# Power-of-two value scales taken from the exponent bits of column sums, with earlier evacuation of the q tile in the attention steps

A Trainium2 kernel in raw Bass, reviewed for correctness before it was run.

## The reference

~~~python
import numpy as np
import jax
import jax.numpy as jnp
def _softmax(x, axis=-1):
    return jax.nn.softmax(x, axis=axis)
def _gelu(x):
    return jax.nn.gelu(x, approximate=True)
def _silu(x):
    return jax.nn.silu(x)
def _sigmoid(x):
    return jax.nn.sigmoid(x)
def _layernorm(x, axis=-1, eps=1e-05):
    m = jnp.mean(x, axis=axis, keepdims=True)
    v = jnp.var(x, axis=axis, keepdims=True)
    return (x - m) / jnp.sqrt(v + eps)
def _scatter_add(tgt, idx, src, axis=0):
    return tgt.at[idx].add(src)
def _segment_sum(src, seg, n):
    return jax.ops.segment_sum(src, seg, n)
kernel_name = 'mk_gnn_resnorm_d1_gnn_r8_9e3543'
def setup_inputs(seed: int=0):
    np.random.seed(seed)
    _w = jnp.asarray
    def _rec_inputs():
        import jax
        import jax.numpy as jnp
        _gk = jax.random.key(seed)
        x = -0.0005963 + 1.001 * jax.random.normal(jax.random.fold_in(_gk, 1), (384, 1024), jnp.float32)
        src = jax.random.randint(jax.random.fold_in(_gk, 2), (6144,), 0, 384, jnp.int32)
        dst = jax.random.randint(jax.random.fold_in(_gk, 3), (6144,), 0, 384, jnp.int32)
        _o = jnp.argsort(dst, stable=True)
        src = src[_o]
        dst = dst[_o]
        edge_type_5 = jax.random.randint(jax.random.fold_in(_gk, 12), (6144,), 0, 5, jnp.int32)
        return (x, src, dst, edge_type_5)
    x, src, dst, edge_type_5 = _rec_inputs()
    def _L0_gnn_setup():
        import jax, jax.numpy as jnp
        import numpy as np
        N = 384
        E = 12288
        IN_F = 1024
        OUT_F = 1024
        H = 16
        D = OUT_F // H
        NUM_ETYPES = 4
        def _build_mask(edge_index, edge_type, edge_type_weights, dtype):
            src, dst = (edge_index[0], edge_index[1])
            w = jax.nn.softplus(edge_type_weights)
            mask = jnp.full((N, N), -jnp.inf, dtype=dtype)
            mask = mask.at[src, dst].set(w[edge_type - 1])
            diag = jnp.diagonal(mask)
            idx = jnp.arange(N)
            mask = mask.at[idx, idx].set(jnp.where(jnp.isneginf(diag), w[3], diag))
            return mask
        key = jax.random.key(seed)
        ks = jax.random.split(key, 20)
        p = lambda k, shape: jax.random.normal(k, shape, dtype=jnp.float32) * 0.02
        return {'x': jax.random.normal(ks[0], (N, IN_F), dtype=jnp.float32), 'edge_index': jax.random.randint(ks[1], (2, E), 0, N), 'edge_type': jax.random.randint(ks[2], (E,), 1, NUM_ETYPES + 1), 'edge_type_weights': jnp.ones((NUM_ETYPES,), jnp.float32) + 0.1 * jax.random.normal(ks[3], (NUM_ETYPES,), dtype=jnp.float32), 'wq': p(ks[4], (OUT_F, IN_F)), 'bq': p(ks[5], (OUT_F,)), 'wk': p(ks[6], (OUT_F, IN_F)), 'bk': p(ks[7], (OUT_F,)), 'wv': p(ks[8], (OUT_F, IN_F)), 'bv': p(ks[9], (OUT_F,)), 'wiq': p(ks[10], (OUT_F, OUT_F)), 'biq': p(ks[11], (OUT_F,)), 'wik': p(ks[12], (OUT_F, OUT_F)), 'bik': p(ks[13], (OUT_F,)), 'wiv': p(ks[14], (OUT_F, OUT_F)), 'biv': p(ks[15], (OUT_F,)), 'wo': p(ks[16], (OUT_F, OUT_F)), 'bo': p(ks[17], (OUT_F,))}
    _L0_gnn_all = _L0_gnn_setup()
    _L0_gnn_in = {k: v for k, v in _L0_gnn_all.items() if k in ('edge_type_weights', 'wq', 'bq', 'wk', 'bk', 'wv', 'bv', 'wiq', 'biq', 'wik', 'bik', 'wiv', 'biv', 'wo', 'bo')}
    del _L0_gnn_all
    return {'x': x, 'src': src, 'dst': dst, 'edge_type_5': edge_type_5, 'L0_gnn_edge_type_weights': _L0_gnn_in['edge_type_weights'], 'L0_gnn_wq': _L0_gnn_in['wq'], 'L0_gnn_bq': _L0_gnn_in['bq'], 'L0_gnn_wk': _L0_gnn_in['wk'], 'L0_gnn_bk': _L0_gnn_in['bk'], 'L0_gnn_wv': _L0_gnn_in['wv'], 'L0_gnn_bv': _L0_gnn_in['bv'], 'L0_gnn_wiq': _L0_gnn_in['wiq'], 'L0_gnn_biq': _L0_gnn_in['biq'], 'L0_gnn_wik': _L0_gnn_in['wik'], 'L0_gnn_bik': _L0_gnn_in['bik'], 'L0_gnn_wiv': _L0_gnn_in['wiv'], 'L0_gnn_biv': _L0_gnn_in['biv'], 'L0_gnn_wo': _L0_gnn_in['wo'], 'L0_gnn_bo': _L0_gnn_in['bo']}
def reference(x, src, dst, edge_type_5, L0_gnn_edge_type_weights, L0_gnn_wq, L0_gnn_bq, L0_gnn_wk, L0_gnn_bk, L0_gnn_wv, L0_gnn_bv, L0_gnn_wiq, L0_gnn_biq, L0_gnn_wik, L0_gnn_bik, L0_gnn_wiv, L0_gnn_biv, L0_gnn_wo, L0_gnn_bo):
    import jax
    import jax.numpy as jnp
    def _L0_gnn_ref(x, edge_index, edge_type, edge_type_weights, wq, bq, wk, bk, wv, bv, wiq, biq, wik, bik, wiv, biv, wo, bo):
        import jax, jax.numpy as jnp
        import numpy as np
        N = 384
        E = 12288
        IN_F = 1024
        OUT_F = 1024
        H = 16
        D = OUT_F // H
        NUM_ETYPES = 4
        def _build_mask(edge_index, edge_type, edge_type_weights, dtype):
            src, dst = (edge_index[0], edge_index[1])
            w = jax.nn.softplus(edge_type_weights)
            mask = jnp.full((N, N), -jnp.inf, dtype=dtype)
            mask = mask.at[src, dst].set(w[edge_type - 1])
            diag = jnp.diagonal(mask)
            idx = jnp.arange(N)
            mask = mask.at[idx, idx].set(jnp.where(jnp.isneginf(diag), w[3], diag))
            return mask
        q = x @ wq.T + bq
        k = x @ wk.T + bk
        v = x @ wv.T + bv
        q2 = (q @ wiq.T + biq).reshape(N, H, D).transpose(1, 0, 2)
        k2 = (k @ wik.T + bik).reshape(N, H, D).transpose(1, 0, 2)
        v2 = (v @ wiv.T + biv).reshape(N, H, D).transpose(1, 0, 2)
        mask = _build_mask(edge_index, edge_type, edge_type_weights, x.dtype)
        scale = 1.0 / np.sqrt(D).astype(np.float32)
        scores = jnp.einsum('hnd,hmd->hnm', q2, k2) * scale + mask[None]
        attn = jax.nn.softmax(scores, axis=-1)
        out = jnp.einsum('hnm,hmd->hnd', attn, v2)
        out = out.transpose(1, 0, 2).reshape(N, OUT_F)
        return out @ wo.T + bo
    edge_index = jnp.stack([src, dst])
    x = _layernorm(x + _L0_gnn_ref(x, edge_index, edge_type_5, L0_gnn_edge_type_weights, L0_gnn_wq, L0_gnn_bq, L0_gnn_wk, L0_gnn_bk, L0_gnn_wv, L0_gnn_bv, L0_gnn_wiq, L0_gnn_biq, L0_gnn_wik, L0_gnn_bik, L0_gnn_wiv, L0_gnn_biv, L0_gnn_wo, L0_gnn_bo), axis=-1)
    return x
_drawn_inputs = setup_inputs
def setup_inputs(seed=0):
    import zlib
    import numpy as np
    out = dict(_drawn_inputs(seed))
    spreads = {}
    factors = {'L0_gnn_edge_type_weights': 28.539,
     'L0_gnn_wq': 5.221,
     'L0_gnn_bq': 8.0,
     'L0_gnn_wk': 5.217,
     'L0_gnn_bk': 64.0,
     'L0_gnn_bv': 7.157,
     'L0_gnn_wiq': 5.218,
     'L0_gnn_biq': 8.0,
     'L0_gnn_wik': 5.209,
     'L0_gnn_bik': 64.0,
     'L0_gnn_biv': 4.508,
     'L0_gnn_bo': 2.875}
    for name, (base, spread) in spreads.items():
        noise = np.random.default_rng([zlib.crc32(name.encode()), seed]).standard_normal(out[name].shape)
        drawn = base * np.exp(spread * noise) if base else spread * noise
        out[name] = jnp.asarray(drawn.astype(out[name].dtype))
    for name, factor in factors.items():
        out[name] = (out[name] * factor).astype(out[name].dtype)
    return out
~~~

## The kernel before

This version passed the check below.

Parts that the change does not touch are left out, as marked.

~~~python
from contextlib import ExitStack
import concourse.bass as bass
import numpy as np
from concourse import mybir
F32 = mybir.dt.float32
F32R = mybir.dt.float32r
BF16 = mybir.dt.bfloat16
FP16 = mybir.dt.float16
I32 = mybir.dt.int32
ACT = mybir.ActivationFunctionType
ALU = mybir.AluOpType
AX_X = mybir.AxisListType.X
ds = bass.ds
P = 128
N = 384
NT = N // P
F = 1024
KT = F // P
HEADS = 16
D = F // HEADS
PAIRS = HEADS // 2
HALF = 512
ETYPES = 4
LN_EPS = 1e-5
E = 6144
CHUNKS = E // P
GC = 8
GROUPS = CHUNKS // GC
GE = GC * P
WC = 4
WINDOWS = CHUNKS // WC
BEYOND = float(1 << 18)
RING = 4
L1_TILES = 3 * KT
IV_TILE = L1_TILES
PAIR_TILE = IV_TILE + KT
WO_TILE = PAIR_TILE + 2 * PAIRS
TILES = WO_TILE + KT
LAST_TILES = TILES - RING
SCORE_PLACE = 3
VALUE_PLACE = 3
LEAD = 2
POOL_TILE = PAIR_TILE + LEAD
FIRST_TILES = 2
WARM_UP = 9
START = N + FIRST_TILES * P
HALVES = (slice(0, HALF), slice(HALF, F))
V2_PIECES = [[(2 * n + h, HALVES[h]) for h in range(2)] for n in range(NT)]
OUT_PIECES = [[(6, HALVES[0]), (7, HALVES[1])], [(4, HALVES[0]), (1, HALVES[1])],
              [(3, HALVES[0]), (5, slice(HALF, F - HALF // 2)), (2, slice(F - HALF // 2, F))]]
NEG = -3.0e38
UP = float(1 << 15)
FULL = float(1 << 15)
LEAST = 1e-25
SCALE = 1.0 / 8.0
def gnn_layer(nc, start, x_rows, weights, bias_cols, bias_rows, edge_weights, edge_cols, edge_rows,
              key_rows, mask_cells, out):
    with ExitStack() as ctx:
        def sb(name, shape, dt):
            return ctx.enter_context(nc.sbuf_tensor(name, shape, dt))
        def sem(name):
            return ctx.enter_context(nc.semaphore(name))
        x_hi, x_lo = sb("x_hi", [P, KT, N], F32R), sb("x_lo", [P, KT, N], F32R)
        att_hi, att_lo = x_hi, x_lo
        h_hi, h_lo = sb("h_hi", [P, L1_TILES, N], F32R), sb("h_lo", [P, L1_TILES, N], F32R)
        V0 = 2 * KT
        q_hi, k_hi = h_hi[:, V0:V0 + 2, :], h_hi[:, V0 + 2:V0 + 4, :]
        q_lo, k_lo = h_lo[:, V0:V0 + 2, :], h_lo[:, V0 + 2:V0 + 4, :]
        w_raw = sb("w_raw", [P, RING, F], F32)
        w_hi, w_lo = sb("w_hi", [P, RING, F], F32R), sb("w_lo", [P, RING, F], F32R)
        shared = sb("shared", [P, NT * F + 2 * NT * N], F32)
        v2_flat = shared[:, 0:NT * F]
        v2 = v2_flat.rearrange("p (n f) -> p n f", n=NT)
        vp = sb("vp", [P, 2, 2, NT, P], FP16)
        v_scale = sb("v_scale", [P, F], F32)
        back = sb("back", [P, KT], F32)
        ones = sb("ones", [P, P], BF16)
        probs_flat = shared[:, NT * F:NT * F + 2 * NT * N]
        probs = probs_flat.rearrange("p (a n) -> p a n", n=N)
        mask = sb("mask", [P, NT, N], F32)
        ident = sb("ident", [P, P], F32)
        res = sb("res", [P, NT, F], F32)
        scratch = sb("scratch", [P, 3 * 2 * NT * N // 2], F32)
        tables, used = [], 0
        for width in (F, P, 3 * CHUNKS, 2 * P, P, CHUNKS, CHUNKS, CHUNKS, 5 * CHUNKS, CHUNKS):
            tables.append(scratch[:, used:used + width])
            used += width
        row, zeros, ec_flat, er_flat, er_key_flat, key, cell_flat, cell_value, one_value_flat, n_later = tables
        ec = ec_flat.bitcast(I32).rearrange("p (a c) -> p a c", a=3)
        er = er_flat[0:CHUNKS, :].bitcast(I32).rearrange("c (a e) -> c a e", a=2)
        er_key = er_key_flat[0:CHUNKS, :]
        cell = cell_flat.bitcast(I32)
        one_value = one_value_flat.rearrange("p (v c) -> p v c", v=5)
        planes = [scratch[:, NT * N * i:NT * N * (i + 1)].bitcast(FP16) for i in range(3)]
        plane_hi = planes[0].rearrange("p (h b n) -> p h b n", h=2, b=NT)
        turned_hi, turned_lo = (p.rearrange("p (h b m q) -> p h b m q", h=2, b=NT, m=NT) for p in planes[1:])
        bcol = sb("bcol", [P, L1_TILES + 2 * PAIRS], F32)
        neg_max, row_sum, row_inv = (sb(n, [P, 2 * NT], F32) for n in ("neg_max", "row_sum", "row_inv"))
        downs = sb("downs", [P, NT], F32)
        stats = sb("stats", [P, NT, 18], F32)
        mean_var = sb("mean_var", [P, NT, 2], F32)
        std = sb("std", [P, NT], F32)
        rstd, shift = sb("rstd", [P, NT], F32), sb("shift", [P, NT], F32)
        h_hi_flat, h_lo_flat = (h[:, :, :].rearrange("p b n -> p (b n)") for h in (h_hi, h_lo))
        plane_lo_odd = sb("plane_lo_odd", [P, NT, N], FP16)
        plane_lo = [probs_flat[:, 0:NT * N // 2].bitcast(FP16).rearrange("p (b n) -> p b n", b=NT), plane_lo_odd]
        v_size = [probs_flat[:, F:F + HALF].bitcast(BF16), probs_flat[:, F + HALF:2 * F].bitcast(BF16),
                  plane_lo_odd[:, :, :].rearrange("p b n -> p (b n)")[:, 0:F].bitcast(BF16)]
        def w_part(t, s, cols):
# ... lines 110 to 116 left out
            return start_raw(k)[:, 0:N]
        def first_raw(k):
            return start_raw(k)[:, N:START].rearrange("p (t c) -> p t c", t=FIRST_TILES)
        def first_part(w, k):
            return w[:, 0:FIRST_TILES, k * P:(k + 1) * P]
        keyb = probs_flat[:, 0:2 * GE].rearrange("p (s e) -> p s e", s=2)
        bo_row = probs_flat[:, 0:F]
        res_flat = res[:, :, :].rearrange("p a b -> p (a b)")
        later = res_flat[:, 0:WC * P // 2].bitcast(BF16)
        unread = res_flat[:, GE:2 * GE].bitcast(mybir.dt.uint8).rearrange("p (s e) -> p s e", s=8)
        ew, ew_abs, ew_exp, ew_ln, ew_pos, soft = (
            sb(n, [P, ETYPES], F32) for n in ("ew", "ew_abs", "ew_exp", "ew_ln", "ew_pos", "soft"))
        bank = [ctx.enter_context(nc.psum_tensor(f"bank{i}", [P, HALF], F32)) for i in range(8)]
        acc = bank[6:8]
        size_bank = bank[4:6]
        layer_acc = bank[4:8]
        score_bank = bank[0:6]
        ROW_TILES = (0, 2, 4, 1, 3, 5)
        att_bank = bank[0]
        def v_pair(a):
            return v2[:, :, ds(a * P, P)]
        def v_part(par, z):
            return vp[:, par, z, :, :]
        raw_loaded = [sem(f"raw_loaded{s}") for s in range(RING)]
        start_loaded = [sem(f"start_loaded{k}") for k in range(KT)]
        small_loaded = sem("small_loaded")
        edges_loaded = sem("edges_loaded")
        scratch_stored = sem("scratch_stored")
        table_made, table_filled = sem("table_made"), sem("table_filled")
        values_ready = sem("values_ready")
        cells_ready, cells_stored = sem("cells_ready"), sem("cells_stored")
# ... lines 148 to 166 left out
        sizes_made, sums_done, sums_read = sem("sizes_made"), sem("sums_done"), sem("sums_read")
        scales_made, back_made = sem("scales_made"), sem("back_made")
        v_scaled, vp_hi_done, vp_hi_seen, vp_done = (
            sem(n) for n in ("v_scaled", "vp_hi_done", "vp_hi_seen", "vp_done"))
# ... lines 171 to 187 left out
        def _(sp):
# ... lines 189 to 261 left out
            for n in range(NT):
                for h, half in enumerate(HALVES):
                    if n < NT - 1:
                        sp.wait_ge(out_act, 2 * n + h + 1)
                    else:
                        sp.wait_ge((out_dve, out_act)[h], (1, 2 * n + 1)[h])
                    sp.dma_start(out[n * P:(n + 1) * P, half], res[:, n, half]).then_inc(stored, 16)
            sp.wait_ge(stored, 16 * 2 * NT)
        @block.gpsimd
        def _(pool):
            nc.gpsimd.memset(later[:, :], 1.0).then_inc(pool_step, 1)
            nc.gpsimd.memset(ident[:, :], 0.0).then_inc(pool_step, 1)
            pool.wait_ge(pool_step, 2)
            nc.gpsimd.affine_select(out=later[:, :], in_=later[:, :], compare_op=ALU.is_gt, fill=0.0, base=0,
# ... lines 276 to 314 left out
            def step(j, par):
# ... lines 316 to 324 left out
                elif isinstance(j, int) and j == 1:
                    pool.wait_ge(scales_made, 1)
                    scale_values(0)
                    scale_values(1)
# ... lines 329 to 353 left out
        def _(act):
# ... lines 355 to 371 left out
            def third_high(h):
                act.wait_ge((third_half_loaded, raw_loaded[FIRST_TILES])[h], 16)
                nc.scalar.activation(w_hi[:, FIRST_TILES, HALVES[h]], w_raw[:, FIRST_TILES, HALVES[h]], ACT.Copy)\
                    .then_inc((third_half_hi, w_hi_done)[h], 1)
            for k in range(KT):
# ... lines 377 to 385 left out
            def group(g, first=False):
                for s in range(RING):
                    t = RING * g + s
                    if not (first and s == 0):
                        high_part(t + LEAD, (s + LEAD) % RING, g + 1 + (s + LEAD) // RING)
                    act.wait_ge(tile_done, t + 1)
# ... lines 392 to 396 left out
            for t in range(IV_TILE, PAIR_TILE):
                split(t + LEAD, (t + LEAD) % RING, (t + LEAD) // RING + 1)
                if t == IV_TILE + RING:
                    nc.scalar.activation(ew_abs[:, 0:1], zeros[:, 0:1], ACT.Exp)
            def evacuate(t, u, slot, which):
                act.wait_ge(tile_done, t + 1)
                nc.scalar.activation((q_hi, k_hi)[which][:, slot, :], acc[which][:, 0:N],
                                     ACT.Identity, bias=bcol[:, ds(u, 1)]).then_inc(pair_hi, 1)
            def att_high(a):
                act.wait_ge(pv_done, NT * a + NT)
                nc.scalar.activation(att_hi[:, ds(a, 1), :].rearrange("p a n -> p (a n)"), att_bank[:, 0:N],
                                     ACT.Copy, scale=back[:, ds(a, 1)]).then_inc(att_hi_done, 1)
            def size(n):
                act.wait_ge(v2_ready, 2 * n + 2)
                nc.scalar.activation(v_size[n], v2[:, n, :], ACT.Abs).then_inc(sizes_made, 1)
            def v_high(a, par):
                act.wait_ge(v_scaled, a + 1)
                nc.scalar.activation(v_part(par, 0), v_pair(a), ACT.Copy).then_inc(vp_hi_done, 1)
            def exps(a, places):
                for place in places:
                    act.wait_ge(masked, 2 * NT * a + (place + 1))
                    nc.scalar.activation(probs[:, place, :], probs[:, place, :], ACT.Exp,
                                         bias=neg_max[:, place:place + 1], scale=-1.0,
                                         accum_out=row_sum[:, place:place + 1]).then_inc(exp_done, 1)
            def high_planes(a, places):
                for place in places:
                    h, b = divmod(place, NT)
                    if b == 0:
                        if not (isinstance(a, int) and a == 0):
                            act.wait_ge(turned_hi_landed[h], 16 * a)
                        act.wait_ge(inv_ready, 2 * a + (h + 1))
                    nc.scalar.activation(plane_hi[:, h, b, :], probs[:, place, :], ACT.Copy,
                                         scale=row_inv[:, place:place + 1]).then_inc(plane_hi_done, 1)
            def softmax(a, q_tile=None, k_tile=None):
                exps(a, range(0, 4))
                if q_tile is not None:
                    evacuate(*q_tile)
                exps(a, (4,))
                high_planes(a, range(0, 2))
                exps(a, (5,))
                high_planes(a, range(2, 4))
                if k_tile is not None:
                    evacuate(*k_tile)
                high_planes(a, range(4, 6))
            def step(j, par, first=0):
                t = PAIR_TILE + 2 * j
                a = j - 1
                s0 = (2 * par + LEAD) % RING
                raws = (t + LEAD) // RING + 1 if isinstance(j, int) else first
                attend = not (isinstance(j, int) and j < 1)
                more = not (isinstance(j, int) and j < 2)
                if not attend:
                    size(0)
                if isinstance(j, int) and j == 2:
                    act.wait_ge(back_made, 1)
                    v_high(0, 0)
                split(t + LEAD, s0, raws)
                if not attend:
                    for n in range(1, NT):
                        size(n)
                if more:
                    v_high(a, 1 - par)
                split(t + LEAD + 1, s0 + 1, raws)
                q_tile = (t, L1_TILES + 2 * j, par, 0)
                k_tile = (t + 1, L1_TILES + 1 + 2 * j, par, 1)
                if not attend:
                    evacuate(*q_tile)
                    evacuate(*k_tile)
                elif not more:
                    softmax(a, q_tile, k_tile)
                elif isinstance(j, int) and j == 2:
                    softmax(a, q_tile)
                    evacuate(*k_tile)
                    att_high(j - 2)
                else:
                    softmax(a)
                    evacuate(*q_tile)
                    att_high(j - 2)
                    evacuate(*k_tile)
            for j in range(4):
                step(j, j % 2)
            with act.Fori(2, PAIRS // 2) as jj:
                step(2 * jj, 0, first=jj + (PAIR_TILE + LEAD) // RING + 1)
                step(2 * jj + 1, 1, first=jj + (PAIR_TILE + 2 + LEAD) // RING + 1)
            a = PAIRS - 1
            split(WO_TILE + 2, 2, (WO_TILE + 2) // RING + 1)
            v_high(a, 1)
            split(WO_TILE + 3, 3, (WO_TILE + 3) // RING + 1)
            softmax(a)
            att_high(a - 1)
            act.wait_ge(tile_done, WO_TILE)
            for i in range(RING):
                high_part(LAST_TILES + i, i, LAST_TILES // RING + 1)
            att_high(a)
            for n in range(NT):
# ... lines 492 to 494 left out
                act.wait_ge(rstd_ready, n + 1)
                for half in HALVES if n < NT - 1 else HALVES[1:]:
                    nc.scalar.activation(res[:, n, half], res[:, n, half], ACT.Identity, bias=shift[:, n:n + 1],
                                         scale=rstd[:, n:n + 1]).then_inc(out_act, 1)
        @block.vector
        def _(dve):
            steps = [0, 0]
            def then_settle(ins):
                steps[1] += 1
                ins.then_inc(dve_step, 1)
                dve.wait_ge(dve_step, steps[0] + steps[1])
            def new_part(before):
                steps[0], steps[1] = before, 0
            nc.vector.memset(zeros[:, :], 0.0).then_inc(consts_dve, 1)
            nc.vector.memset(mask[:, :, :], NEG).then_inc(acc_free, 2)
            nc.vector.memset(downs[:, :], 1.0 / UP)
            nc.vector.memset(ones[:, :], 1.0)
            def low_part(t, s):
                dve.wait_ge(w_hi_done, t + 1)
                cols = slice(0, F)
                hi, lo = w_part(t, s, cols)
                nc.vector.tensor_tensor(lo, w_raw[:, s, cols], hi.bitcast(F32), ALU.subtract)\
                    .then_inc(w_lo_dve, 1)
            def start_low(k):
                dve.wait_ge(*((first_hi, k + 1) if k < KT - 1 else (w_hi_done, FIRST_TILES)))
                nc.vector.tensor_tensor(first_part(w_lo, k), first_raw(k), first_part(w_hi, k).bitcast(F32),
                                        ALU.subtract)\
                    .then_inc(*((first_lo, 1) if k < KT - 1 else (w_lo_dve, FIRST_TILES)))
                dve.wait_ge(x_hi_done, k + 1)
                nc.vector.tensor_tensor(x_lo[:, k, :], x_raw(k), x_hi[:, k, :].bitcast(F32),
                                        ALU.subtract).then_inc(x_lo_done, 1)
            def third_low(h):
                dve.wait_ge((third_half_hi, w_hi_done)[h], (1, FIRST_TILES + 1)[h])
                nc.vector.tensor_tensor(w_lo[:, FIRST_TILES, HALVES[h]], w_raw[:, FIRST_TILES, HALVES[h]],
                                        w_hi[:, FIRST_TILES, HALVES[h]].bitcast(F32), ALU.subtract)\
                    .then_inc((third_half_lo, w_lo_dve)[h], 1)
            for k in range(KT):
# ... lines 532 to 534 left out
            dve.wait_ge(edges_loaded, 32)
            nc.vector.scalar_tensor_tensor(out=er_key[:, :], in0=er[:, 0, :], scalar=float(N), in1=er[:, 1, :],
                                           op0=ALU.mult, op1=ALU.add).then_inc(edge_prep, 1)
            dve.wait_ge(consts, 2)
            then_settle(nc.vector.scalar_tensor_tensor(out=key[:, :], in0=ec[:, 0, :], scalar=float(N),
                                                       in1=ec[:, 1, :], op0=ALU.mult, op1=ALU.add))
            def value_table():
                then_settle(nc.vector.tensor_scalar(ew_pos[:, :], ew[:, :], 0.0, None, ALU.max))
                dve.wait_ge(softplus_ln, 1)
                then_settle(nc.vector.tensor_tensor(soft[:, :], ew_ln[:, :], ew_pos[:, :], ALU.add))
                then_settle(nc.vector.tensor_scalar(soft[:, :], soft[:, :], 1.0 / SCALE, None, ALU.mult))
                for t in range(NT):
                    block_t = mask[:, t, t * P:(t + 1) * P]
                    ins = nc.vector.tensor_scalar(block_t, ident[:, :], 0.0, NEG, ALU.is_equal, ALU.mult)
                then_settle(ins)
                for t in range(NT):
                    block_t = mask[:, t, t * P:(t + 1) * P]
                    ins = nc.vector.scalar_tensor_tensor(out=block_t, in0=ident[:, :],
                                                         scalar=soft[:, ETYPES - 1:ETYPES], in1=block_t,
                                                         op0=ALU.mult, op1=ALU.add)
                ins.then_inc(table_made, 1)
                for c in range(ETYPES + 1):
                    w = (c - 1) % ETYPES
                    ins = nc.vector.tensor_scalar(one_value[:, c, :], ec[:, 2, :], float(c), soft[:, w:w + 1],
                                                  ALU.is_equal, ALU.mult)
                then_settle(ins)
                nc.vector.reduce_sum(cell_value[:, :], one_value[:, :, :].rearrange("p v c -> p c v"), axis=AX_X)\
                    .then_inc(values_ready, 1)
            def count_later(g, slot, chunks):
                for c in chunks:
                    n = P * (WC - c % WC)
                    nc.vector.scalar_tensor_tensor(
                        out=unread[:, c, 0:n],
                        in0=keyb[:, slot, P * c:P * c + n].rearrange("p a e -> p (a e)"),
                        scalar=key[:, ds(GC * g + c, 1)], in1=later[:, 0:n],
                        op0=ALU.is_equal, op1=ALU.mult, accum_out=n_later[:, ds(GC * g + c, 1)]).then_inc(dve_step, 1)
                    steps[1] += 1
            def choose_cells(g):
                mine = ds(GC * g, GC)
                dve.wait_ge(dve_step, steps[0] + steps[1])
                nc.vector.scalar_tensor_tensor(out=cell[:, mine], in0=n_later[:, mine], scalar=BEYOND,
                                               in1=key[:, mine], op0=ALU.mult, op1=ALU.add)\
                    .then_inc(cells_ready, 1)
            def evacuate(t, s):
                dve.wait_ge(acc_hi, t + 1)
                nc.vector.scalar_tensor_tensor(
# ... lines 581 to 585 left out
            def group(g, slot):
                t = RING * g
                for s in range(RING):
# ... lines 589 to 591 left out
                    count_later(g, slot, range(2 * s, 2 * s + 1))
                    evacuate(t + s, s)
                    count_later(g, slot, range(2 * s + 1, 2 * s + 2))
                choose_cells(g)
            evacuate(0, 0)
            low_part(FIRST_TILES + 1, FIRST_TILES + 1)
            evacuate(1, 1)
            low_part(FIRST_TILES + LEAD, 0)
            evacuate(FIRST_TILES, FIRST_TILES)
            value_table()
            low_part(FIRST_TILES + 1 + LEAD, 1)
            evacuate(FIRST_TILES + 1, FIRST_TILES + 1)
            dve.wait_ge(rows_loaded, 16)
            count_later(0, ds(0, 1), range(GC))
            choose_cells(0)
            before = steps[1]
            STEPS_PER_GROUP = GC
# ... lines 609 to 618 left out
            for n in range(NT):
                for h in range(2):
                    if 2 * n + h < 5:
                        dve.wait_ge(v2_acc, 2 * n + h + 1)
                    else:
                        dve.wait_ge(tile_done, PAIR_TILE)
                    nc.vector.tensor_tensor(v2[:, n, h * HALF:(h + 1) * HALF], bank[2 * n + h][:, :],
                                            row[:, h * HALF:(h + 1) * HALF], ALU.add).then_inc(v2_ready, 1)
            def evacuate_pair(u, slot, which):
                dve.wait_ge(pair_hi, (u - L1_TILES) + 1)
                nc.vector.scalar_tensor_tensor(
                    out=(q_lo, k_lo)[which][:, slot, :], in0=acc[which][:, 0:N], scalar=bcol[:, ds(u, 1)],
                    in1=(q_hi, k_hi)[which][:, slot, :].bitcast(F32),
                    op0=ALU.add, op1=ALU.subtract).then_inc(acc_free, 1)
            def value_sums():
                dve.wait_ge(sums_done, 1)
                for k in range(KT):
                    col = k * P % HALF
                    ins = nc.vector.scalar_tensor_tensor(
                        out=v_scale[:, k * P:(k + 1) * P], in0=size_bank[k * P // HALF][:, col:col + P],
                        scalar=LEAST, in1=ident[:, :], op0=ALU.max, op1=ALU.mult, accum_out=back[:, k:k + 1])
                then_settle(ins)
                nc.vector.tensor_scalar(back[:, :], back[:, :], 1.0 / (FULL * UP), None, ALU.mult)\
                    .then_inc(back_made, 1)
                for h, half in enumerate(HALVES):
                    ins = nc.vector.tensor_scalar(v_scale[:, half], size_bank[h][:, :], LEAST, 1.0 / FULL, ALU.max,
                                                  ALU.mult)
                ins.then_inc(sums_read, 1)
            def value_scales():
                dve.wait_ge(sums_read, 1)
                nc.vector.reciprocal(v_scale[:, :], v_scale[:, :]).then_inc(scales_made, 1)
            def att_low(a):
                dve.wait_ge(att_hi_done, a + 1)
                att = ds(a, 1)
                nc.vector.scalar_tensor_tensor(
                    out=att_lo[:, att, :].rearrange("p a n -> p (a n)"), in0=att_bank[:, 0:N], scalar=back[:, att],
                    in1=att_hi[:, att, :].rearrange("p a n -> p (a n)").bitcast(F32),
                    op0=ALU.mult, op1=ALU.subtract).then_inc(att_lo_done, 1)
            def mask_scores(a, place):
                i = ROW_TILES[place]
                if place == 0 and not (isinstance(a, int) and a == 0):
                    dve.wait_ge(turned_lo_landed[0], 16 * a)
                if place == NT and not (isinstance(a, int) and a == 0):
                    dve.wait_ge(plane_lo_done, 2 * NT * a)
                dve.wait_ge(scores_ready, 2 * NT * a + (i + 1))
                dve.sem_inc(scores_seen, 1)
                nc.vector.tensor_tensor_reduce(out=probs[:, place, :], in0=score_bank[i][:, 0:N],
                                               in1=mask[:, i // 2, :], scale=-SCALE, scalar=3.0e38, op0=ALU.add,
                                               op1=ALU.min, accum_out=neg_max[:, place:place + 1]).then_inc(masked, 1)
            def invert(a, h):
                dve.wait_ge(exp_done, 2 * NT * a + NT * (h + 1))
                cols = slice(NT * h, NT * (h + 1))
                then_settle(nc.vector.tensor_tensor(row_inv[:, cols], row_sum[:, cols], downs[:, :], ALU.mult))
                then_settle(nc.vector.reciprocal(row_inv[:, cols], row_inv[:, cols]))
                dve.sem_inc(inv_ready, 1)
            def low_planes(a, places):
                for place in places:
                    h, b = divmod(place, NT)
                    if b and not h:
                        dve.wait_ge(plane_lo_done, 2 * NT * a + place)
                    if place == NT and not (isinstance(a, int) and a == 0):
                        dve.wait_ge(turned_lo_landed[1], 16 * a)
                    dve.wait_ge(plane_hi_done, 2 * NT * a + (place + 1))
                    nc.vector.scalar_tensor_tensor(out=plane_lo[h][:, b, :], in0=probs[:, place, :],
                                                   scalar=row_inv[:, place:place + 1], in1=plane_hi[:, h, b, :],
                                                   op0=ALU.mult, op1=ALU.subtract).then_inc(plane_lo_done, 1)
            def attention(a, q_tile=None, k_tile=None):
                if isinstance(a, int) and a == 0:
                    dve.wait_ge(mask_loaded, 16)
                    dve.wait_ge(res_ready, NT)
                for place in range(5):
                    mask_scores(a, place)
                invert(a, 0)
                mask_scores(a, 5)
                if q_tile is not None:
                    evacuate_pair(*q_tile)
                low_planes(a, (0, 1))
                invert(a, 1)
                low_planes(a, range(2, 4))
                if k_tile is not None:
                    evacuate_pair(*k_tile)
                low_planes(a, range(4, 6))
            def step(j, par):
                t = PAIR_TILE + 2 * j
                a = j - 1
                more = not (isinstance(j, int) and j < 2)
                q_tile = (L1_TILES + 2 * j, par, 0)
                k_tile = (L1_TILES + 1 + 2 * j, par, 1)
                if isinstance(j, int) and j < 1:
                    evacuate_pair(*q_tile)
                    value_sums()
                    evacuate_pair(*k_tile)
                    value_scales()
                elif not more:
                    attention(a, q_tile, k_tile)
                elif isinstance(j, int) and j == 2:
                    attention(a, q_tile)
                    evacuate_pair(*k_tile)
                    att_low(j - 2)
                else:
                    attention(a)
                    evacuate_pair(*q_tile)
                    att_low(j - 2)
                    evacuate_pair(*k_tile)
            SOFTMAX_STEPS = 4
            for j in range(4):
                step(j, j % 2)
            before = steps[0] + steps[1]
            with dve.Fori(2, PAIRS // 2) as jj:
                new_part(2 * SOFTMAX_STEPS * jj + (before - 4 * SOFTMAX_STEPS))
                step(2 * jj, 0)
                step(2 * jj + 1, 1)
                assert steps[1] == 2 * SOFTMAX_STEPS
            new_part(before + 2 * SOFTMAX_STEPS * (PAIRS // 2 - 2))
            a = PAIRS - 1
            attention(a)
            for pair in (a - 1, a):
                att_low(pair)
            for n in range(NT):
                for i, (b, cols) in enumerate(OUT_PIECES[n]):
                    part = res[:, n, cols]
                    dve.wait_ge(y_ready, 2 * n + i + 1)
                    then_settle(nc.vector.tensor_tensor(part, bank[b][:, 0:cols.stop - cols.start], part, ALU.add))
                    ins = nc.vector.bn_stats(stats[:, n, 6 * i:6 * i + 6], part)
                then_settle(ins)
                nc.vector.bn_aggr(mean_var[:, n, :], stats[:, n, 0:6 * i + 6]).then_inc(var_ready, 1)
                dve.wait_ge(std_ready, n + 1)
                then_settle(nc.vector.reciprocal(rstd[:, n:n + 1], std[:, n:n + 1]))
                nc.vector.scalar_tensor_tensor(out=shift[:, n:n + 1], in0=mean_var[:, n, 0:1], scalar=-1.0,
                                               in1=rstd[:, n:n + 1], op0=ALU.mult, op1=ALU.mult)\
                    .then_inc(rstd_ready, 1)
            left = res[:, n, HALVES[0]]
            nc.vector.tensor_scalar(left, left, mean_var[:, n, 0:1], rstd[:, n:n + 1],
                                    ALU.subtract, ALU.mult).then_inc(out_dve, 1)
        @block.tensor
        def _(pe):
            def tile_ready(t, pair_tile=False):
                if pair_tile and not (isinstance(t, int) and t < POOL_TILE):
                    pe.wait_ge(w_lo_pool, t + 1 - POOL_TILE)
                else:
# ... lines 759 to 764 left out
            def by_nodes(pieces, t, left_hi, left_lo, start, stop):
                last = []
                for i, (left, which) in enumerate(((left_hi, 0), (left_hi, 1), (left_lo, 0))):
                    for b, cols in pieces:
                        ins = pe.matmul(bank[b][:, 0:cols.stop - cols.start], left,
# ... lines 770 to 825 left out
            def scores(a, par):
                pe.wait_ge(pair_hi, 2 * a + 2)
                pe.wait_ge(acc_free, L1_TILES + 3 + 2 * a)
                for b in range(NT):
                    q = slice(b * P, (b + 1) * P)
                    for left, right in ((q_hi, k_hi), (q_lo, k_hi), (q_hi, k_lo)):
                        if b == 0 and right is k_lo:
                            pe.wait_ge(acc_free, L1_TILES + 4 + 2 * a)
                        for h in range(2):
                            here = slice(h * D, (h + 1) * D)
                            ins = pe.matmul(score_bank[2 * b + h][:, 0:N], left[here, par, q], right[here, par, :],
                                            start=(left is q_hi and right is k_hi), stop=(right is k_lo))
                            if right is k_lo:
                                ins.then_inc(scores_ready, 1)
            def values(a, par):
# ... lines 841 to 850 left out
                                            vp[:, par, z, m, rows], turned[:, h, :, m, :],
                                            start=(start and m == 0), stop=(stop and m == NT - 1))
                        if stop:
                            ins.then_inc(pv_done, 1)
                for h in range(2):
                    pe.wait_ge(turned_hi_landed[h], 16 * a + 16)
                for z in range(2):
                    products(turned_hi, z, start=(z == 0))
                for h in range(2):
                    pe.wait_ge(turned_lo_landed[h], 16 * a + 16)
                products(turned_lo, 0, stop=True)
            def sum_sizes():
                pe.wait_ge(sizes_made, NT)
                for n in range(NT):
                    for b, half in zip(size_bank, HALVES):
                        ins = pe.matmul(b[:, :], ones[:, :], v_size[n][:, half], start=(n == 0), stop=(n == NT - 1))
                ins.then_inc(sums_done, 1)
            def step(j, par):
                start = isinstance(j, int) and j < 1
                more = not (isinstance(j, int) and j < 2)
                a = j - 1
                t = PAIR_TILE + 2 * j
                for which in range(2):
                    tile_ready(t + which, pair_tile=True)
                    pe.wait_ge(acc_free, L1_TILES + 2 * j + (which + 1))
                    for k in range(KT):
                        ins = by_outputs(acc[which][:, 0:N], 2 * par + which, k, h_hi[:, which * KT + k, :],
                                         h_lo[:, which * KT + k, :])
                        if k == KT - 1:
                            ins.then_inc(tile_done, 1)
                        if start:
# ... lines 882 to 884 left out
                        if which == 0 and k == SCORE_PLACE:
                            if not (isinstance(j, int) and j < 3):
                                pe.wait_ge(att_lo_done, j - 2)
                            if isinstance(a, int) and a == 0:
                                pe.wait_ge(v2_ready, 2 * NT)
                                pe.wait_ge(sums_read, 1)
                            scores(a, 1 - par)
                            if more and not (isinstance(j, int) and j < 4):
                                values(j - 2, par)
                        if which == 1 and k == VALUE_PLACE and isinstance(j, int) and j == 2:
# ... lines 895 to 902 left out
            left, right = slice(0, 1), slice(1, 2)
            def project(n, k, pieces=slice(None)):
                if n == 0:
                    if k == 1 and pieces == left:
# ... lines 907 to 942 left out
_OUT = (N, F)
def kernel(x, src, dst, edge_type_5, L0_gnn_edge_type_weights, L0_gnn_wq, L0_gnn_bq, L0_gnn_wk, L0_gnn_bk,
# ... lines 945 to 973 left out
    args = [nc.dram_tensor(n, v.shape, mybir.dt.from_np(v.dtype), kind="ExternalInput").ap()
            for n, v in arrays.items()]
    key_rows = nc.dram_tensor("key_rows", (GROUPS, GE), F32, kind="Internal").ap()
    mask_cells = nc.dram_tensor("mask_cells", (N * N, 1), F32, kind="Internal").ap()
    out = nc.dram_tensor("out", _OUT, F32, kind="ExternalOutput").ap()
# ... lines 979 to 982 left out
~~~

## The change

The change replaces the reciprocal-based scaling of the value matrix by exact powers of two. The column sums come out of the matmul already multiplied by 2^-13, their exponent bits are masked for the scale back, and an XOR gives the exact inverse, so the reciprocal over 1024 columns goes away and `scales_made` is raised earlier. The ScalarE size passes move behind the weight splits. From the fourth step on, the q projection is evacuated inside the softmax, between planes 2 and 3, so the next step's scores can start sooner.

~~~diff
--- before.py
+++ after.py
@@ -49,10 +49,10 @@
 OUT_PIECES = [[(6, HALVES[0]), (7, HALVES[1])], [(4, HALVES[0]), (1, HALVES[1])],
               [(3, HALVES[0]), (5, slice(HALF, F - HALF // 2)), (2, slice(F - HALF // 2, F))]]
 NEG = -3.0e38
 UP = float(1 << 15)
-FULL = float(1 << 15)
-LEAST = 1e-25
+PART = 1.0 / (1 << 13)
+EXPONENT = 0x7F000000
 SCALE = 1.0 / 8.0
 def gnn_layer(nc, start, x_rows, weights, bias_cols, bias_rows, edge_weights, edge_cols, edge_rows,
               key_rows, mask_cells, out):
     with ExitStack() as ctx:
@@ -73,9 +73,9 @@
         v2 = v2_flat.rearrange("p (n f) -> p n f", n=NT)
         vp = sb("vp", [P, 2, 2, NT, P], FP16)
         v_scale = sb("v_scale", [P, F], F32)
         back = sb("back", [P, KT], F32)
-        ones = sb("ones", [P, P], BF16)
+        parts = sb("parts", [P, P], BF16)
         probs_flat = shared[:, NT * F:NT * F + 2 * NT * N]
         probs = probs_flat.rearrange("p (a n) -> p a n", n=N)
         mask = sb("mask", [P, NT, N], F32)
         ident = sb("ident", [P, P], F32)
@@ -128,8 +128,9 @@
             sb(n, [P, ETYPES], F32) for n in ("ew", "ew_abs", "ew_exp", "ew_ln", "ew_pos", "soft"))
         bank = [ctx.enter_context(nc.psum_tensor(f"bank{i}", [P, HALF], F32)) for i in range(8)]
         acc = bank[6:8]
         size_bank = bank[4:6]
+        diagonal = probs_flat[:, 2 * F:2 * F + P]
         layer_acc = bank[4:8]
         score_bank = bank[0:6]
         ROW_TILES = (0, 2, 4, 1, 3, 5)
         att_bank = bank[0]
@@ -426,16 +427,19 @@
                             act.wait_ge(turned_hi_landed[h], 16 * a)
                         act.wait_ge(inv_ready, 2 * a + (h + 1))
                     nc.scalar.activation(plane_hi[:, h, b, :], probs[:, place, :], ACT.Copy,
                                          scale=row_inv[:, place:place + 1]).then_inc(plane_hi_done, 1)
-            def softmax(a, q_tile=None, k_tile=None):
+            def softmax(a, q_tile=None, k_tile=None, q_late=None):
                 exps(a, range(0, 4))
                 if q_tile is not None:
                     evacuate(*q_tile)
                 exps(a, (4,))
                 high_planes(a, range(0, 2))
                 exps(a, (5,))
-                high_planes(a, range(2, 4))
+                high_planes(a, (2,))
+                if q_late is not None:
+                    evacuate(*q_late)
+                high_planes(a, (3,))
                 if k_tile is not None:
                     evacuate(*k_tile)
                 high_planes(a, range(4, 6))
             def step(j, par, first=0):
@@ -444,20 +448,20 @@
                 s0 = (2 * par + LEAD) % RING
                 raws = (t + LEAD) // RING + 1 if isinstance(j, int) else first
                 attend = not (isinstance(j, int) and j < 1)
                 more = not (isinstance(j, int) and j < 2)
-                if not attend:
-                    size(0)
                 if isinstance(j, int) and j == 2:
                     act.wait_ge(back_made, 1)
                     v_high(0, 0)
                 split(t + LEAD, s0, raws)
                 if not attend:
-                    for n in range(1, NT):
-                        size(n)
+                    size(0)
                 if more:
                     v_high(a, 1 - par)
                 split(t + LEAD + 1, s0 + 1, raws)
+                if not attend:
+                    for n in range(1, NT):
+                        size(n)
                 q_tile = (t, L1_TILES + 2 * j, par, 0)
                 k_tile = (t + 1, L1_TILES + 1 + 2 * j, par, 1)
                 if not attend:
                     evacuate(*q_tile)
@@ -468,10 +472,9 @@
                     softmax(a, q_tile)
                     evacuate(*k_tile)
                     att_high(j - 2)
                 else:
-                    softmax(a)
-                    evacuate(*q_tile)
+                    softmax(a, q_late=q_tile)
                     att_high(j - 2)
                     evacuate(*k_tile)
             for j in range(4):
                 step(j, j % 2)
@@ -507,9 +510,9 @@
                 steps[0], steps[1] = before, 0
             nc.vector.memset(zeros[:, :], 0.0).then_inc(consts_dve, 1)
             nc.vector.memset(mask[:, :, :], NEG).then_inc(acc_free, 2)
             nc.vector.memset(downs[:, :], 1.0 / UP)
-            nc.vector.memset(ones[:, :], 1.0)
+            nc.vector.memset(parts[:, :], PART)
             def low_part(t, s):
                 dve.wait_ge(w_hi_done, t + 1)
                 cols = slice(0, F)
                 hi, lo = w_part(t, s, cols)
@@ -631,23 +634,23 @@
                     in1=(q_hi, k_hi)[which][:, slot, :].bitcast(F32),
                     op0=ALU.add, op1=ALU.subtract).then_inc(acc_free, 1)
             def value_sums():
                 dve.wait_ge(sums_done, 1)
+                for h, half in enumerate(HALVES):
+                    ins = nc.vector.tensor_scalar(v_scale[:, half].bitcast(I32), size_bank[h][:, :].bitcast(I32),
+                                                  EXPONENT, EXPONENT, ALU.bitwise_and, ALU.bitwise_xor)
+                ins.then_inc(scales_made, 1)
                 for k in range(KT):
                     col = k * P % HALF
                     ins = nc.vector.scalar_tensor_tensor(
-                        out=v_scale[:, k * P:(k + 1) * P], in0=size_bank[k * P // HALF][:, col:col + P],
-                        scalar=LEAST, in1=ident[:, :], op0=ALU.max, op1=ALU.mult, accum_out=back[:, k:k + 1])
-                then_settle(ins)
-                nc.vector.tensor_scalar(back[:, :], back[:, :], 1.0 / (FULL * UP), None, ALU.mult)\
-                    .then_inc(back_made, 1)
-                for h, half in enumerate(HALVES):
-                    ins = nc.vector.tensor_scalar(v_scale[:, half], size_bank[h][:, :], LEAST, 1.0 / FULL, ALU.max,
-                                                  ALU.mult)
+                        out=diagonal, in0=size_bank[k * P // HALF][:, col:col + P], scalar=1.0, in1=ident[:, :],
+                        op0=ALU.mult, op1=ALU.mult, accum_out=back[:, k:k + 1])
                 ins.then_inc(sums_read, 1)
-            def value_scales():
+            def scale_back():
                 dve.wait_ge(sums_read, 1)
-                nc.vector.reciprocal(v_scale[:, :], v_scale[:, :]).then_inc(scales_made, 1)
+                then_settle(nc.vector.tensor_scalar(back[:, :].bitcast(I32), back[:, :].bitcast(I32), EXPONENT, None,
+                                                    ALU.bitwise_and))
+                nc.vector.tensor_scalar(back[:, :], back[:, :], 1.0 / UP, None, ALU.mult).then_inc(back_made, 1)
             def att_low(a):
                 dve.wait_ge(att_hi_done, a + 1)
                 att = ds(a, 1)
                 nc.vector.scalar_tensor_tensor(
@@ -681,9 +684,9 @@
                     dve.wait_ge(plane_hi_done, 2 * NT * a + (place + 1))
                     nc.vector.scalar_tensor_tensor(out=plane_lo[h][:, b, :], in0=probs[:, place, :],
                                                    scalar=row_inv[:, place:place + 1], in1=plane_hi[:, h, b, :],
                                                    op0=ALU.mult, op1=ALU.subtract).then_inc(plane_lo_done, 1)
-            def attention(a, q_tile=None, k_tile=None):
+            def attention(a, q_tile=None, k_tile=None, q_late=None):
                 if isinstance(a, int) and a == 0:
                     dve.wait_ge(mask_loaded, 16)
                     dve.wait_ge(res_ready, NT)
                 for place in range(5):
@@ -693,9 +696,12 @@
                 if q_tile is not None:
                     evacuate_pair(*q_tile)
                 low_planes(a, (0, 1))
                 invert(a, 1)
-                low_planes(a, range(2, 4))
+                low_planes(a, (2,))
+                if q_late is not None:
+                    evacuate_pair(*q_late)
+                low_planes(a, (3,))
                 if k_tile is not None:
                     evacuate_pair(*k_tile)
                 low_planes(a, range(4, 6))
             def step(j, par):
@@ -707,18 +713,17 @@
                 if isinstance(j, int) and j < 1:
                     evacuate_pair(*q_tile)
                     value_sums()
                     evacuate_pair(*k_tile)
-                    value_scales()
+                    scale_back()
                 elif not more:
                     attention(a, q_tile, k_tile)
                 elif isinstance(j, int) and j == 2:
                     attention(a, q_tile)
                     evacuate_pair(*k_tile)
                     att_low(j - 2)
                 else:
-                    attention(a)
-                    evacuate_pair(*q_tile)
+                    attention(a, q_late=q_tile)
                     att_low(j - 2)
                     evacuate_pair(*k_tile)
             SOFTMAX_STEPS = 4
             for j in range(4):
@@ -862,9 +867,9 @@
             def sum_sizes():
                 pe.wait_ge(sizes_made, NT)
                 for n in range(NT):
                     for b, half in zip(size_bank, HALVES):
-                        ins = pe.matmul(b[:, :], ones[:, :], v_size[n][:, half], start=(n == 0), stop=(n == NT - 1))
+                        ins = pe.matmul(b[:, :], parts[:, :], v_size[n][:, half], start=(n == 0), stop=(n == NT - 1))
                 ins.then_inc(sums_done, 1)
             def step(j, par):
                 start = isinstance(j, int) and j < 1
                 more = not (isinstance(j, int) and j < 2)
~~~

## The check

The check is the build for the chip, then a run in the instruction-level simulator with its race detector on. The run must end, and the outputs must be finite and agree with the reference within bounds. The ways it can end:

A. it passes
B. a data race: two accesses to the same memory (SBUF, PSUM or DRAM) that nothing orders, a PSUM bank conflict among them
C. a semaphore race: a wait that different increments can meet, or an increment or clear that is not ordered with a wait and can change what the wait sees
D. deadlock or hang: instructions wait on each other for ever, whether the build finds the cycle, the simulator stops, or the run times out
E. NaN or inf turns up in an output or on the way
F. wrong values: finite, but they differ from the reference by more than the check allows
G. a read of memory that was never written or still holds another tile's data, or an access out of bounds
H. the build refuses the kernel: no space, an operand or instruction that the hardware rules do not allow, or a check of the builder such as low-precision accumulation
I. the chip stops the program with an error

## The review, before the run

**Value scales, numerics.** `EXPONENT` keeps an even exponent field e, and the XOR gives 254 − e, so `v_scale` is exactly 1/s. The scale back is s · `1.0 / UP`, which undoes `downs`. Since s ≤ sum/2^13 < 4s, |v|/s stays below about 2^15 plus bf16 rounding, within fp16. A zero sum gives 2^127 · 0 = 0 and `back` = 0. The diagonal sum adds exact zeros to one value, so masking `back` finds the same exponent as masking the bank. Safe.

**Bitwise operands.** Both sides are int32 views, both ops of the pair are bitwise, and the immediate is a positive int32. A bit-vector immediate is a raw pattern, so a small doubt remains about how the builder encodes it.

**Banks 4 and 5.** PE writes them in `sum_sizes`, and DVE reads them after `sums_done`. PE overwrites them in `scores(0)` only after `pe.wait_ge(sums_read, 1)`. That increment is now on the last of the eight diagonal reads, after both scale reads. Safe.

**`v_scale` and `back`.** Pool waits on `scales_made`, which sits on the second half's write. Nothing writes `v_scale` afterwards. `scale_back` waits on `sums_read`, settles, then raises `back_made`. The count of `then_settle` in step 0 is still one, so `before` and the `Fori` bases hold.

**ScalarE order in step 0.** The splits of tiles 34 and 35 need slots freed by tiles 30 and 31, not the size sums. All three `size` calls still precede `evacuate`. No cycle.

**`q_late`.** ACT waits for tile t inside the softmax. PE's tile t needs the scores of pair j − 1, whose q and k are ready, and from j = 4 on also `values(j - 2)`, whose planes were made in the previous step. It needs nothing from planes 3 to 5 of this step. DVE runs `low_planes(a, (2,))` before it waits on `pair_hi`, and ACT has already made plane 2. The order q then k on `pair_hi` and `acc_free` is unchanged. The q slot's last readers, `scores(j - 2)`, precede `tile_done` t + 1 on PE.

**`diagonal`, the new dump buffer.** It is columns 2048 to 2175 of `probs_flat`, which has 2304. `keyb` and `v_size` end at 2048, and the later write of probability row 5 comes after the wait on `sums_read`. Bounds and foreign users are safe.

Its own writers are not. The loop `for k in range(KT)` issues eight `scalar_tensor_tensor` instructions, all with `out=diagonal`. Only the last carries an increment, and no `dve.wait_ge` stands between them. That makes seven consecutive write-after-write pairs on the same 128 columns, ordered by program order alone.

The old loop wrote eight disjoint slices, `out=v_scale[:, k * P:(k + 1) * P]`, and settled before those bytes were written again.

The rest of the kernel's VectorE code treats same-engine conflicts as needing a semaphore, even beyond read-after-write:
- `count_later` gives its never-read output eight slots, `unread[:, c, 0:n]`, and `choose_cells` waits before the slots come round again.
- `low_planes` waits on VectorE's own `plane_lo_done` when plane b lands on bytes that an earlier VectorE instruction only read.
- `mask_scores` does the same at `place == NT`.

These waits cost time and would serve no purpose if program order counted as ordering. A detector that needs them for write-after-read should also report the repeated dump. The value left in `diagonal` is never used, so the results would be right; the report would be a race alone.

The place that deserves least trust is `out=diagonal` in `value_sums`. The remaining doubt is whether the detector lets one engine's writes to identical addresses pass.

Chances: A 27%, B 59%, C 1%, D 3%, E 1%, F 4%, G 1%, H 3%, I 1%.

Forecast: B

## The result

The version failed with a data race.

~~~text
RaceCondition: Single-core race (core 0)
WRITE(shared) without proper synchronization with prior op WRITE(shared) which is DVE instruction #158, but this WRITE is only synchronized with DVE instructions through #154.
Prior Instruction I-1626 : DVE TensorScalarPtr out=[dt.float32@shared_set+5120:[[5376, 128], [1, 128]], dt.float32@back_set:[[8, 128], [1, 1]]] in=[dt.float32@bank4_set:[[512, 128], [1, 128]], 1, dt.float32@ident_set:[[128, 128], [1, 128]]] op0=AluOpType.mult reverse0=False op1=AluOpType.mult reverse1=False apply_transpose=False is_tensor_scalar_addr=False is_scalar_tensor_tensor=True is_tensor_tensor_scan=False negate_second_output=False 
Current Instruction I-1627 : DVE TensorScalarPtr out=[dt.float32@shared_set+5120:[[5376, 128], [1, 128]], dt.float32@back_set+1:[[8, 128], [1, 1]]] in=[dt.float32@bank4_set+128:[[512, 128], [1, 128]], 1, dt.float32@ident_set:[[128, 128], [1, 128]]] op0=AluOpType.mult reverse0=False op1=AluOpType.mult reverse1=False apply_transpose=False is_tensor_scalar_addr=False is_scalar_tensor_tensor=True is_tensor_tensor_scan=False negate_second_output=False 
~~~

## The repair

A later version passed the same check. Against the failing version:

~~~diff
--- before.py
+++ after.py
@@ -123,19 +123,18 @@
         bo_row = probs_flat[:, 0:F]
         res_flat = res[:, :, :].rearrange("p a b -> p (a b)")
         later = res_flat[:, 0:WC * P // 2].bitcast(BF16)
         unread = res_flat[:, GE:2 * GE].bitcast(mybir.dt.uint8).rearrange("p (s e) -> p s e", s=8)
         ew, ew_abs, ew_exp, ew_ln, ew_pos, soft = (
             sb(n, [P, ETYPES], F32) for n in ("ew", "ew_abs", "ew_exp", "ew_ln", "ew_pos", "soft"))
         bank = [ctx.enter_context(nc.psum_tensor(f"bank{i}", [P, HALF], F32)) for i in range(8)]
         acc = bank[6:8]
         size_bank = bank[4:6]
-        diagonal = probs_flat[:, 2 * F:2 * F + P]
         layer_acc = bank[4:8]
         score_bank = bank[0:6]
         ROW_TILES = (0, 2, 4, 1, 3, 5)
         att_bank = bank[0]
         def v_pair(a):
             return v2[:, :, ds(a * P, P)]
         def v_part(par, z):
             return vp[:, par, z, :, :]
         raw_loaded = [sem(f"raw_loaded{s}") for s in range(RING)]
@@ -636,19 +635,19 @@
             def value_sums():
                 dve.wait_ge(sums_done, 1)
                 for h, half in enumerate(HALVES):
                     ins = nc.vector.tensor_scalar(v_scale[:, half].bitcast(I32), size_bank[h][:, :].bitcast(I32),
                                                   EXPONENT, EXPONENT, ALU.bitwise_and, ALU.bitwise_xor)
                 ins.then_inc(scales_made, 1)
                 for k in range(KT):
                     col = k * P % HALF
                     ins = nc.vector.scalar_tensor_tensor(
-                        out=diagonal, in0=size_bank[k * P // HALF][:, col:col + P], scalar=1.0, in1=ident[:, :],
+                        out=probs_flat[:, F + k * P:F + (k + 1) * P], in0=size_bank[k * P // HALF][:, col:col + P], scalar=1.0, in1=ident[:, :],
                         op0=ALU.mult, op1=ALU.mult, accum_out=back[:, k:k + 1])
                 ins.then_inc(sums_read, 1)
             def scale_back():
                 dve.wait_ge(sums_read, 1)
                 then_settle(nc.vector.tensor_scalar(back[:, :].bitcast(I32), back[:, :].bitcast(I32), EXPONENT, None,
                                                     ALU.bitwise_and))
                 nc.vector.tensor_scalar(back[:, :], back[:, :], 1.0 / UP, None, ALU.mult).then_inc(back_made, 1)
             def att_low(a):
                 dve.wait_ge(att_hi_done, a + 1)
~~~

## Which parts matter

Each of these was run through the same check:

- only the part of the repair at lines 645 to 645 (from `out=diagonal, in0=size_bank[k * P // HALF][:, col:col + P], scalar=1.0`) of the failing version: passed the check

## Why

The fault is the destination in `value_sums`. The loop `for k in range(KT)` issues eight VectorE instructions with `out=diagonal`, and `diagonal = probs_flat[:, 2 * F:2 * F + P]` is the same 128 columns each time. Only the instruction after which `ins.then_inc(sums_read, 1)` is written, the eighth, carries an increment. No `dve.wait_ge` stands inside the loop.

The message fits the first two trips.
- `probs_flat` begins at NT · F = 3072 in `shared`, and `diagonal` begins 2 · F = 2048 further on. The sum is 5120, the offset in `dt.float32@shared_set+5120` on both instructions.
- The prior instruction reads `bank4_set` at 0 and accumulates into `back_set` at 0, so it is k = 0.
- The current instruction reads `bank4_set+128` and accumulates into `back_set+1`, so it is k = 1.

The `accum_out` columns differ, and the inputs are only read. The one conflict is the write of k = 1 over the write of k = 0.

The detector says that the prior write is "DVE instruction #158", while the current one is "only synchronized with DVE instructions through #154". The last wait before the loop is `dve.wait_ge(sums_done, 1)`. Whatever it orders lies before that wait, so it cannot cover k = 0, which is issued after it. For this detector, program order on VectorE does not order two writes to the same bytes.

The former loop had eight disjoint destinations, `out=v_scale[:, k * P:(k + 1) * P]`. It also called `then_settle(ins)` before those bytes were written again. The change turned eight slices into one dump and dropped that settle.

The repair gives each trip its own slice, `out=probs_flat[:, F + k * P:F + (k + 1) * P]`, columns 1024 to 2047 in all. No two of the eight writes overlap any more.

Those columns are also `v_size[0]` and `v_size[1]`, which PE reads in `sum_sizes`. The increment of `sums_done` stands after the last of those matmuls, and VectorE waits for it before the loop, so the reuse is ordered. The later VectorE writes of `probs` rows come after `dve.wait_ge(sums_read, 1)` in `scale_back`.

The run of the replaced `out=` line alone passed the check. That line is therefore the whole repair, and it removes the conflict instead of hiding it. Deleting the definition of `diagonal` only clears away an unused name. The exponent masks, the 2^-13 factor, the moved `size` calls and the `q_late` evacuation all remain in the passing version, so none of them caused a failure in this check.

Keeping one dump and settling between trips should also satisfy the detector, at the cost of seven more waits; not run. The evidence does not show how the detector numbers instructions, so which one is #154 stays open.

## On a chip

Nothing shown points to harm from this conflict on a chip. By the code, no instruction reads the values left in `diagonal`, the sums go to separate columns of `back`, and the next owner of those columns writes only after `sums_read`. The Trainium skill's page "VectorE: DVE Perf Modes" reports stale data for an unsynchronised read-after-write on the same engine, but it gives no measurement of two writes to the same bytes.

## The review in hindsight

The forecast was right, in both letter and place. The deciding step was to treat the new dump's "own writers" as a separate question after bounds and foreign users had been closed, and to count "seven consecutive write-after-write pairs on the same 128 columns".

The waits in `low_planes` and `mask_scores` were sound evidence that the detector does not accept program order on VectorE. The old loop's disjoint slices and settle are weaker evidence, since that settle was also needed before the next instruction read `back`.

The prediction that results would be right and only a race reported also held as far as the runs go: the repaired version keeps all the arithmetic and passes. The doubt about the encoding of the bitwise immediate is closed by the same run. No real flaw stands out.

## What to carry to other kernels

When an instruction is wanted only for its `accum_out`, its ordinary output is still a write, and the race detector counts it even if nothing reads it. In a loop of such instructions, either give each trip its own slice or put a semaphore wait or an explicit drain between trips. When a change folds disjoint outputs into one scratch region, check the region's writers against one another, on the same engine too. Before borrowing slices from another buffer, check that a wait covers the buffer's last readers and writers, and that its next owner waits for the borrowed writes.
